# A change to a kernel

A Trainium2 kernel in raw Bass. Each change is traced through the code before it is run; then its result is given, and at the end why.

## The inputs

From the reference program:

~~~python
kernel_name = 'mk_adj_resnorm_d2_adj_r2_afcbfd'
_drawn_inputs = setup_inputs
def setup_inputs(seed: int=0):
    np.random.seed(seed)
    _w = jnp.asarray
    def _rec_inputs():
        import jax
        import jax.numpy as jnp
        _gk = jax.random.key(seed)
        x = -0.0002928 + 1 * jax.random.normal(jax.random.fold_in(_gk, 1), (8, 1024, 128), jnp.float32)
        _a = jax.random.bernoulli(jax.random.fold_in(_gk, 2), 0.0078125, (8, 1024, 1024))
        _a = jnp.logical_or(_a, jnp.swapaxes(_a, -1, -2))
        _a = jnp.logical_or(_a, jnp.eye(1024, dtype=bool))
        adj = _a.astype(jnp.int32)
        return (x, adj)
    x, adj = _rec_inputs()
    def _L0_gnn_setup():
        import jax, jax.numpy as jnp
        import numpy as np
        UNITS = 128
        NUM_HEADS = 8
        HEAD_DIM = UNITS // NUM_HEADS
        B, N = (8, 1024)
        key = jax.random.key(seed)
        ks = jax.random.split(key, 7)
        node_features = jax.random.normal(ks[0], (B, N, UNITS), dtype=jnp.float32)
        adjacency_matrix = jax.random.randint(ks[1], (B, N, N), 0, 2, dtype=jnp.int32)
        s = 1.0 / np.sqrt(UNITS)
        Wq = jax.random.normal(ks[2], (UNITS, UNITS), dtype=jnp.float32) * s
        Wk = jax.random.normal(ks[3], (UNITS, UNITS), dtype=jnp.float32) * s
        Wv = jax.random.normal(ks[4], (UNITS, UNITS), dtype=jnp.float32) * s
        Wo = jax.random.normal(ks[5], (UNITS, UNITS), dtype=jnp.float32) * s
        bo = jnp.zeros((UNITS,), dtype=jnp.float32)
        return {'node_features': node_features, 'adjacency_matrix': adjacency_matrix, 'Wq': Wq, 'Wk': Wk, 'Wv': Wv, 'Wo': Wo, 'bo': bo}
    _L0_gnn_all = _L0_gnn_setup()
    _L0_gnn_in = {k: v for k, v in _L0_gnn_all.items() if k in ('Wq', 'Wk', 'Wv', 'Wo', 'bo')}
    del _L0_gnn_all
    def _L1_gnn_setup():
        import jax, jax.numpy as jnp
        import numpy as np
        B, S, DIN, DOUT = (8, 1024, 128, 128)
        ALPHA = 0.2
        NEG = -9000000000000000.0
        key = jax.random.key(seed)
        k1, k2, k3, k4 = jax.random.split(key, 4)
        x = jax.random.normal(k1, (B, S, DIN), dtype=jnp.float32)
        adj = jax.random.randint(k2, (B, S, S), 0, 2, dtype=jnp.int32)
        limW = float(np.sqrt(6.0 / (DIN + DOUT)))
        lima = float(np.sqrt(6.0 / (2 * DOUT + 1)))
        W = jax.random.uniform(k3, (DOUT, DIN), jnp.float32, -limW, limW)
        a = jax.random.uniform(k4, (1, 2 * DOUT), jnp.float32, -lima, lima)
        return {'x': x, 'adj': adj, 'W': W, 'a': a}
    _L1_gnn_all = _L1_gnn_setup()
    _L1_gnn_in = {k: v for k, v in _L1_gnn_all.items() if k in ('W', 'a')}
    del _L1_gnn_all
    return {'x': x, 'adj': adj, 'L0_gnn_Wq': _L0_gnn_in['Wq'], 'L0_gnn_Wk': _L0_gnn_in['Wk'], 'L0_gnn_Wv': _L0_gnn_in['Wv'], 'L0_gnn_Wo': _L0_gnn_in['Wo'], 'L0_gnn_bo': _L0_gnn_in['bo'], 'L1_gnn_W': _L1_gnn_in['W'], 'L1_gnn_a': _L1_gnn_in['a']}
def setup_inputs(seed=0):
    import zlib
    import numpy as np
    out = dict(_drawn_inputs(seed))
    spreads = {'L0_gnn_bo': (0.0, 0.1)}
    factors = {}
    for name, (base, spread) in spreads.items():
        noise = np.random.default_rng([zlib.crc32(name.encode()), seed]).standard_normal(out[name].shape)
        drawn = base * np.exp(spread * noise) if base else spread * noise
        out[name] = jnp.asarray(drawn.astype(out[name].dtype))
    for name, factor in factors.items():
        out[name] = (out[name] * factor).astype(out[name].dtype)
    return out
~~~

## The kernel

This version passes the check below. Parts that the changes do not touch are left out, as marked.

~~~python
from contextlib import ExitStack
import concourse.bass as bass
from concourse import mybir
ALU = mybir.AluOpType
ACT = mybir.ActivationFunctionType
F32 = mybir.dt.float32
BF16 = mybir.dt.bfloat16
F16 = mybir.dt.float16
I32 = mybir.dt.int32
AX_X = mybir.AxisListType.X
EPS = 1e-5
ALPHA = 0.2
BIG = 2.0 ** 30
FLOOR = -1.0e8
NEG_STEP = 4
KPART = (0, 0, 1, 1, 0, 2)
QPART = (0, 1, 0, 1, 2, 0)
BLOCKS = len(KPART)
UNITS = 64
PAIRED = 12
MASKED_BY = ("ssss" "sssm" "ssss" "ssss"
             "ssmm" "msms" "ssmm" "mssm"
             "sssm" "smsm" "sssm" "ssmm"
             "mssm" "ssdm" "mssm" "sssm")
SP_AT = {
    2: [("xT", 1)], 16: [("raw5", 0)], 17: [("raw6", 0)], 19: [("raw7", 0)],
    23: [("raw0", 1)], 26: [("partsq", 1)],
    30: [("partsk", 1), ("shift", 1)], 31: [("raw1", 1)], 35: [("stackq", 1)], 37: [("stackk", 1)],
    38: [("stackr", 1)], 40: [("store0", -2)], 42: [("x", 0), ("raw2", 1)], 51: [("raw3", 1)], 52: [("raw4", 1)],
    55: [("store1", -2)],
}
PE_AT = {
    0: [("out0", -2)], 3: [("out7", -2)], 6: [("out4", -2)], 7: [("ctx0", -1)], 9: [("out6", -2)], 10: [("out3", -2)],
    11: [("ctx1", -1)], 14: [("out1", -2), ("ctxT", -1)], 15: [("out2", -2)], 17: [("wo", -1), ("out5", -2)],
    19: [("q", 1)], 22: [("k", 1)], 27: [("x1T", -1)], 30: [("cc", 1)], 32: [("h0", -1)], 35: [("fi", -1)],
    39: [("h1", -1)], 62: [("v0", 1)], 63: [("v1", 1)],
}
ACT_AT = {
    2: [("mask1", 0), ("acc2", -1)], 4: [("acc3", -1)], 8: [("mask2", 0)], 12: [("mask3", 0)], 14: [("ctxT", -1)],
    15: [("mask4", 0)], 17: [("mask5", 0)], 19: [("q", 1), ("mask6", 0)], 22: [("k", 1)], 24: [("mask7", 0)],
    26: [("x1T", -1)], 30: [("cc", 1)], 32: [("h0", -1)], 34: [("acc0", 0)], 35: [("fi", -1)], 36: [("acc1", 0)], 39: [("h1", -1)],
    62: [("v0", 1)], 63: [("v1", 1), ("mask0", 1)],
}
POOL_AT = {
    6: [("pow1", -1)], 17: [("pow3", -2)], 22: [("pow2", -2), ("hsum", -1)], 51: [("residual", 0)],
}
DVE_AT = {
    1: [("out7", -2)], 5: [("out4", -2)], 7: [("ctx0", -1)], 9: [("out6", -2), ("out3", -2)], 10: [("ctx1", -1)],
    12: [("out1", -2)], 14: [("out2", -2)], 16: [("wo", -1), ("out5", -2), ("stats1", -1)], 17: [("aggr1", -1)],
    18: [("stats3", -2), ("q0", 1)], 21: [("k0", 1), ("norm1", -1)], 25: [("aggr3", -2)],
    26: [("stats2", -2)], 27: [("cc", 1)], 32: [("xsum", 1)], 34: [("aggr2", -2), ("keep0", -1), ("keep1", -1)],
    35: [("atts0", -1)], 38: [("atts1", -1)], 42: [("atts2", -1)], 45: [("atts3", -1)],
    46: [("atts4", -1)], 54: [("atts5", -1)], 56: [("atts6", -1), ("norm2", -2)], 58: [("atts7", -1)],
    59: [("norm3", -2)], 62: [("out0", -1)],
}
CONTEXT_AFTER = 6
QPARTS = (0, 0, 1)
KPARTS = (0, 1, 0)
GROWN = 2.0 ** 11
SHIFT_GROWN = 2.0 ** 7
OFFSET_BITS = -70
EXPONENT = 40.0
FARTHEST = 60.0
def jobs_at(table, b, pos, batches):
    return [(name, b + off) for name, off in table.get(pos, []) if 0 <= b + off < batches]
def context_at(b, pos, batches):
    me, n = (b, pos - CONTEXT_AFTER) if pos >= CONTEXT_AFTER else (b - 1, pos + UNITS - CONTEXT_AFTER)
    return (me, n // 2) if n % 2 == 0 and 0 <= me < batches else None
def unit_at(u):
    c, n = divmod(u, UNITS // 2)
    t, p = divmod(n, 4)
    return c, t, p
def ring_plan(batches):
    uses = []
    for b in range(-1, batches + 2):
        for pos in range(UNITS):
            if 0 <= b < batches:
                uses.append(("unit", b, pos))
            uses += [(name, me, 0) for name, me in jobs_at(PE_AT, b, pos, batches)
                     if not (me == batches - 1 and name[:3] == "out")]
    slot = {use: i % 3 for i, use in enumerate(uses)}
    holder = {use: uses[i - 3] if i >= 3 else None for i, use in enumerate(uses)}
    return slot, holder, uses[-3:]
def masked_count(b, u):
    return b * (UNITS - MASKED_BY.count("m")) + u + 1 - MASKED_BY[:u + 1].count("m")
def build_fast(nc, sems, needed, x, xT, adjT, Wq, Wk, Wv, Wo, bo, W, a, out):
    B, N, D = x.shape
    H = 8
    HD = D // H
    T = N // 128
    HALF = N // 2
    HG = 4
    NG = H // HG
    CONTEXTS = UNITS // 2
    QW = N // 4
    SCALE = 1.0 / float(HD) ** 0.5
    PAIRS = H // 2
    KROWS = len(KPARTS) * HD
    SROWS = KROWS + 1
    HW = D + 2
    VW = 32
    NORM_WEIGHT = 0.5078125
    TINY = 2.0 ** OFFSET_BITS
    X1_NORM = 1.001 * float(D) ** 0.5
    HIGHEST = X1_NORM * ((1.0 - ALPHA) ** 2 + 1.0) ** 0.5
    WIDEST = X1_NORM * ((1.0 - ALPHA) ** 2 + (1.0 + ALPHA) ** 2) ** 0.5
    STACK_DMAS = 6
    SUMS = 2 * VW + 1
    RAW = 2
    LAST_LAG = 3
    slot, holder, last_uses = ring_plan(B)
    with ExitStack() as ctx:
        def sb(name, shape, dt):
            return ctx.enter_context(nc.sbuf_tensor(name, shape, dt))
        def sem(name):
            return sems.enter_context(nc.semaphore(name))
        slots = [ctx.enter_context(nc.psum_tensor(f"slot{i}", [128, N], F32)) for i in range(3)]
        acc = ctx.enter_context(nc.psum_tensor("acc", [128, N], F32))
        ident = sb("ident", [128, 128], F32)
        ones = sb("ones", [128, 128], F32)
        same = sb("same", [128, 128], BF16)
# ... lines 122 to 143 left out
        masks = [sb(f"mask{i}", [128, T, N], BF16) for i in range(2)]
        qst = [sb(f"qst{i}", [128, PAIRS, N], F16) for i in range(2)]
        kst = [sb(f"kst{i}", [128, PAIRS, N], F16) for i in range(2)]
        vst = [sb(f"vst{i}", [128, T, H, HD + 1], F32) for i in range(2)]
# ... lines 148 to 176 left out
        w_of = turn1[:, D:2 * D]
        dencol = turn1[:, 2 * D:3 * D].rearrange("p (h w) -> p h w", h=HG)
        ctxT = [sb(f"ctxT{g}", [128, N], F32)[:] for g in range(NG)]
        ctxn = turn1[:].rearrange("p (t d) -> p t d", t=T)
        x1T = turn1[:]
        ctxnT = turn2
        fi_all = turn2
        partmem = atts[:, 2:4].rearrange("p q t n -> p (q t n)")
        parts = [[partmem.bitcast(F16)[:, (2 * s + i) * N:(2 * s + i + 1) * N] for i in range(2)] for s in range(2)]
        squares = [partmem.bitcast(BF16)[:, (4 + s) * N:(5 + s) * N] for s in range(2)]
        q_scratch = nc.dram_tensor("q_scratch", [H, 3, HD, N], F16, kind="Internal").ap()
        k_scratch = nc.dram_tensor("k_scratch", [H, 3, HD, N], F16, kind="Internal").ap()
        flag_scratch = nc.dram_tensor("flag_scratch", [1, 128], I32, kind="Internal").ap()
        shift_scratch = nc.dram_tensor("shift_scratch", [H, N], F16, kind="Internal").ap()
        PSUM_JOBS = ["q", "k", "cc", "v0", "v1", "ctx0", "ctx1", "ctxT", "wo", "x1T", "h0", "h1", "fi",
                     *[f"out{k}" for k in range(T)]]
        full = {j: sem(f"{j}_full") for j in ["unit", *PSUM_JOBS]}
        taken = {j: sem(f"{j}_taken") for j in PSUM_JOBS}
        exp_done = sem("exp_done")
        masked = sem("masked")
        contexts_done = sem("contexts_done")
        acc_read = [sem(f"acc{g}_read") for g in range(NG)]
        wqk_in = sem("wqk_in")
        consts_in = sem("consts_in")
        bo_in = sem("bo_in")
        consts_made = sem("consts_made")
        setup_mm = sem("setup_mm")
        setup_copied = sem("setup_copied")
        usq_made = sem("usq_made")
        unorm_mm = sem("unorm_mm")
        unorm_made = sem("unorm_made")
        uroot_made = sem("uroot_made")
        bound_made = sem("bound_made")
        xT_in = sem("xT_in")
        x_in = sem("x_in")
        xb_made = sem("xb_made")
        raw_in = [sem(f"raw{i}_in") for i in range(RAW)]
        masks_made = sem("masks_made")
        part0_made = sem("part0_made")
        parts_out = [sem("q_parts_out"), sem("k_parts_out")]
        kmax_made = sem("kmax_made")
        worst_made = sem("worst_made")
        shift_out = sem("shift_out")
# ... lines 220 to 233 left out
        pool_step = sem("pool_step")
        def slot_of(name, me, u=0):
            return slots[slot[name, me, u]]
        def free_for(name, me, u=0):
            was = holder[name, me, u]
            if was is None:
                return exp_done, 0
            return released(*was)
        def released(job, b, n):
            if job != "unit":
                return taken[job], b + 1
            if MASKED_BY[n] == "d":
                return masked, masked_count(b, n)
            return exp_done, b * UNITS + n + 1
        def attention_of(me, k):
            if me == B - 1:
                return [*slots, acc][k // 2][:, k % 2 * HALF:k % 2 * HALF + D + 1]
            return slot_of(f"out{k}", me)[:, 0:D + 1]
        def weights_of(b, u):
            return weights[:, (b * UNITS + u) % PAIRED]
        def reused(b, u):
            return (b * UNITS + u - PAIRED) // 2 + 1
        block = ctx.enter_context(nc.Block())
        bo_row = bo.rearrange("(o d) -> o d", o=1)
        @block.sync
        def _(sp):
            def load_xT(b):
                if b > 0:
                    for name in ("q", "k", "v0", "v1"):
                        sp.wait_ge(full[name], b)
                    sp.wait_ge(xsum_made, b)
                sp.dma_start(xT_sb[:], xT[b]).then_inc(xT_in, 16)
            def load_x(b):
                if b > 0:
                    sp.wait_ge(x1_made, b)
                sp.dma_start(x_sb[:], x[b].rearrange("(t p) d -> p t d", p=128)).then_inc(x_in, 16)
            def load_raw(b, t):
                if b * T + t >= RAW:
                    sp.wait_ge(masks_made, b * T + t - RAW + 1)
                sp.dma_start(raw[t % RAW][:], adjT[b, t * 128:(t + 1) * 128, :]).then_inc(raw_in[t % RAW], 16)
            def send_parts(b, s):
                if b > 0:
                    sp.wait_ge(stack_in[(b - 1) % 2], ((b - 1) // 2 + 1) * 16 * STACK_DMAS)
                sp.wait_ge(taken["qk"[s]], b + 1)
                for r, i in enumerate(QPARTS if s == 0 else KPARTS):
                    sp.dma_start((q_scratch if s == 0 else k_scratch)[:, r], parts[s][i]).then_inc(parts_out[s], 16)
            def send_shift(b):
                if b > 0:
                    sp.wait_ge(stack_in[(b - 1) % 2], ((b - 1) // 2 + 1) * 16 * STACK_DMAS)
                sp.wait_ge(taken["cc"], b + 1)
                sp.dma_start(shift_scratch, negshift[:]).then_inc(shift_out, 16)
            def load_stack(b, what):
                i = b % 2
                if b > 1:
                    sp.wait_ge(full["unit"], (b - 1) * UNITS)
                if what == "q":
                    sp.wait_ge(parts_out[0], (b + 1) * 48)
# ... lines 291 to 296 left out
                for j in range(2):
# ... lines 298 to 301 left out
                    else:
                        scratch = (q_scratch if what == "q" else k_scratch).rearrange("(p j) i d n -> j (i d) p n", j=2)
                        to = (qst if what == "q" else kst)[i]
                        sp.dma_start(to[at:at + KROWS], scratch[j]).then_inc(stack_in[i], 16)
            def store(b, k):
                sp.wait_ge(y_made[k], b + 1)
                tt = slice(4 * k, 4 * k + 4)
                sp.dma_start(out[b].rearrange("(t p) d -> p t d", p=128)[:, tt], x1[b % 2][:, tt]).then_inc(out_done[b % 2], 16)
# ... lines 310 to 324 left out
            def send_flags():
                sp.wait_ge(too_far_made, 1)
                sp.dma_start(flag_scratch.rearrange("o h -> h o"), too_far[:]).then_inc(flags_out, 16)
                sp.wait_ge(flags_out, 16)
                sp.dma_start(too_far_row[:], flag_scratch).then_inc(flags_in, 16)
# ... lines 330 to 340 left out
                    for name, me in jobs_at(SP_AT, b, pos, B):
                        if not (b == -1 and name in ("xT", "raw0", "raw1")):
                            job(name, me)
                    if b == B - 1 and pos == UNITS - 1:
                        send_flags()
            for i in range(2):
                sp.wait_ge(out_done[i], 32 * len(range(i, B, 2)))
        @block.tensor
        def _(pe):
            kw = dict(start=True, stop=True)
            def unit(b, u):
                c, t, p = unit_at(u)
                ps = slot_of("unit", b, u)
                cols = slice(c * HALF, (c + 1) * HALF)
                if b == 0 and u == 0:
                    pe.wait_ge(consts_made, 2)
                if u == 0:
                    pe.wait_ge(stack_in[b % 2], (b // 2 + 1) * 16 * STACK_DMAS)
                pe.wait_ge(*free_for("unit", b, u))
                by_pe = MASKED_BY[u] == "m"
                for j in range(2):
                    rows = slice(64 * j, 64 * j + SROWS)
                    mm = pe.matmul(ps[:, j * HALF:(j + 1) * HALF], kst[b % 2][rows, p, t * 128:(t + 1) * 128],
                                   qst[b % 2][rows, p, cols], start=True, stop=not by_pe)
                if by_pe:
                    pe.wait_ge(masks_made, b * T + t + 1)
                    for j in range(2):
                        to = slice(j * HALF, (j + 1) * HALF)
                        if u % 2 == 0:
                            for i in range(4):
                                rows = slice(VW * i, VW * (i + 1))
                                mm = pe.matmul(ps[rows, to], same[:, rows], masks[b % 2][:, t, cols], start=False, stop=True)
                        else:
                            mm = pe.matmul(ps[:, to], same[:], masks[b % 2][:, t, cols], start=False, stop=True)
                mm.then_inc(full["unit"], 1)
            def context(b, n):
                c, t, p = unit_at(2 * n)
                g = p // 2
                by = MASKED_BY[2 * n:2 * n + 2]
                if "m" in by:
                    pe.wait_ge(exp_done, b * UNITS + 2 * n + by.rindex("m") + 1)
                if by != "mm":
                    pe.wait_ge(masked, masked_count(b, 2 * n + 1))
                if t == 0:
                    pe.wait_ge(acc_read[g], 2 * b + c)
                    pe.wait_ge(taken["v0"], b + 1)
                    pe.wait_ge(taken["v1"], b + 1)
                    if b == 0 and c == 0 and g == 0:
                        pe.wait_ge(unorm_made, 1)
                bank = slice(g * HALF, (g + 1) * HALF)
                for i in range(HG):
                    mm = pe.matmul(acc[VW * i:VW * i + HD + 1, bank], vst[b % 2][:, t, g * HG + i],
                                   weights_of(b, 2 * n + i // 2)[:, i % 2 * HALF:i % 2 * HALF + HALF],
                                   start=(t == 0), stop=(t == T - 1))
                mm.then_inc(contexts_done, 1)
            def att_of(j, k):
                return atts[:, k // 2, j, k % 2 * 128:k % 2 * 128 + 128]
            begun = []
            def last_outs(me):
                for g in range(NG):
                    pe.wait_ge(acc_read[g], 2 * B)
                for use in last_uses:
                    pe.wait_ge(*released(*use))
                def add_keys(j, first):
                    pe.wait_ge(atts_made, me * T + j + 1)
                    for k in range(first, first + 4):
                        pe.matmul(attention_of(me, k), att_of(j, k), hst[:, j, 1:D + 2], start=(j == 0), stop=False)
                    if j == T - 1:
                        pe.wait_ge(hsum_split, me + 1)
                        for k in range(first, first + 4):
                            pe.matmul(attention_of(me, k), pick[:], hparts[:], start=False,
                                      stop=True).then_inc(full[f"out{k}"], 1)
                for j in range(T + LAST_LAG):
                    if j < T:
                        add_keys(j, 0)
                    if j >= LAST_LAG:
                        add_keys(j - LAST_LAG, 4)
            def job(name, me):
                if name[:3] == "out":
# ... lines 420 to 429 left out
                    for j in range(T):
                        pe.matmul(to, att_of(j, k), hst[:, j, 1:D + 2], start=(j == 0), stop=False)
                    pe.matmul(to, pick[:], hparts[:], start=False, stop=True).then_inc(full[name], 1)
                    return
                ps = slot_of(name, me)
# ... lines 435 to 462 left out
                elif name in ("ctx0", "ctx1"):
                    for g in range(NG):
                        pe.wait_ge(acc_read[g], 2 * me + int(name[3]) + 1)
                    for t in range(4):
                        for g in range(NG):
# ... lines 468 to 470 left out
                elif name == "ctxT":
                    for t in range(T):
                        if t % 4 == 0:
                            pe.wait_ge(taken[f"ctx{t // 4}"], me + 1)
                        mm = pe.transpose(ps[:, t * 128:(t + 1) * 128], ctxn[:, t], ident[:])
                elif name == "wo":
                    pe.wait_ge(taken["ctxT"], me + 1)
                    for t in range(T):
                        mm = pe.matmul(ps[:, t * 128:(t + 1) * 128], ctxnT[:, t * 128:(t + 1) * 128], wo[:], **kw)
# ... lines 480 to 485 left out
                elif name in ("h0", "h1"):
                    if me == B - 1 and name == "h0":
                        keep_busy(ps, 5)
                    pe.wait_ge(taken["x1T"], me + 1)
                    for t in range(4):
                        u = 4 * int(name[1]) + t
# ... lines 492 to 496 left out
                elif name == "fi":
                    pe.wait_ge(taken["x1T"], me + 1)
                    for c in range(2):
                        cols = slice(c * HALF, (c + 1) * HALF)
                        mm = pe.matmul(ps[:, cols], uwide[:], x1T[:, cols], **kw)
                mm.then_inc(full[name], 1)
            def fold_second_layer():
                pe.wait_ge(consts_in, 64)
                pe.wait_ge(consts_made, 2)
                for c in range(2):
                    pe.matmul(acc[:, c * HALF:(c + 1) * HALF], ident[:], turn2[:, c * HALF:(c + 1) * HALF], **kw)
                pe.transpose(acc[:, 0:D], w_of, ident[:])
                pe.matmul(acc[:, D:D + 2], w_of, acol[:], **kw)
                pe.matmul(acc[:, 256:256 + D], w_of, awide, **kw)
                mm = pe.matmul(acc[:, 386:387], dencol.rearrange("p h w -> p (h w)"), ones[:, 0:1], **kw)
                mm.then_inc(setup_mm, 1)
            def keep_busy(to, times):
                for _ in range(times):
                    pe.matmul(to[:, 0:HALF], same[:], masks[(B - 2) % 2][:, 0, 0:HALF], **kw)
# ... lines 516 to 518 left out
            for b in range(-1, B + 2):
                for pos in range(UNITS):
# ... lines 521 to 528 left out
                    if b == -1 and pos == UNITS - 1:
                        pe.wait_ge(usq_made, 1)
                        pe.matmul(acc[:, 384:386], ones[:], usq[:], **kw).then_inc(unorm_mm, 1)
        @block.scalar
        def _(act):
            def exp_unit(b, u):
                ps = slot_of("unit", b, u)
                act.wait_ge(full["unit"], b * UNITS + u + 1)
                if MASKED_BY[u] == "d":
                    to = ps[:]
                else:
                    if b * UNITS + u >= PAIRED:
                        act.wait_ge(contexts_done, reused(b, u))
                    to = weights_of(b, u)
                act.activation(to, ps[:], ACT.Exp, scale=SCALE / GROWN ** 2).then_inc(exp_done, 1)
            def make_mask(b, t):
                if b > 1:
                    act.wait_ge(atts_made, (b - 1) * T)
                m = t % RAW
                act.wait_ge(raw_in[m], (b * (T // RAW) + t // RAW + 1) * 16)
                act.activation(masks[b % 2][:, t], raw[m][:], ACT.Relu, bias=cutoff[:], scale=-BIG).then_inc(masks_made, 1)
            def read_acc(b, k):
                c, g = divmod(k, 2)
                act.wait_ge(contexts_done, b * CONTEXTS + (c + 1) * CONTEXTS // 2 - 1 + g)
                act.wait_ge(taken["v1"], b + 1)
                act.wait_ge(full[f"ctx{c}"], b)
                act.activation(ctxT[g][:, c * HALF:(c + 1) * HALF], acc[:, g * HALF:(g + 1) * HALF],
                               ACT.Identity, bias=vbias[b % 2][:, g:g + 1]).then_inc(acc_read[g], 1)
            def job(name, me):
                if name[:3] == "acc":
                    read_acc(me, int(name[3]))
                    return
                if name[:4] == "mask":
                    make_mask(me, int(name[4]))
                    return
                ps = slot_of(name, me)
                act.wait_ge(full[name], me + 1)
                if name in ("q", "k"):
                    if me > 2:
                        for t in range(4, T):
                            act.wait_ge(full[f"out{t}"], me - 2)
                    s = "qk".index(name)
                    act.activation(parts[s][0], ps[:], ACT.Copy, scale=GROWN)
                    act.activation(squares[s], ps[:], ACT.Square).then_inc(part0_made, 1)
                    return
# ... lines 574 to 577 left out
                elif name in ("v0", "v1"):
                    tt = slice(4 * int(name[1]), 4 * int(name[1]) + 4)
                    if me > 1:
                        act.wait_ge(contexts_done, (me - 1) * CONTEXTS)
                    ins = act.activation(vst[me % 2][:, tt, :, 0:HD],
                                         ps[:, 0:HALF].rearrange("p (t h d) -> p t h d", t=4, h=H), ACT.Copy)
                    if name == "v1":
                        if me > 1:
                            for g in range(NG):
                                act.wait_ge(acc_read[g], 2 * (me - 1))
                        act.wait_ge(unorm_made, 1)
                        ins = act.activation(vbias[me % 2][:], ps[:, HALF:HALF + NG], ACT.Identity, bias=denbias[:], scale=TINY)
                elif name == "ctxT":
# ... lines 591 to 615 left out
                elif name == "fi":
                    act.wait_ge(full["wo"], me + 1)
                    act.wait_ge(bound_made, 1)
                    ins = act.activation(fi_all[:], ps[:], ACT.Exp, bias=bound[:])
                ins.then_inc(taken[name], 1)
            def copy_folded():
                act.wait_ge(setup_mm, 1)
                act.activation(wh[:, 0:D], acc[:, 0:D], ACT.Copy)
                act.activation(wh[:, D:D + 1], acc[:, D + 1:D + 2], ACT.Copy, scale=ALPHA - 1.0)
                act.activation(wh[:, D + 1:D + 2], acc[:, D + 1:D + 2], ACT.Copy)
                act.activation(ucol[:], acc[:, D:D + 2], ACT.Copy)
                act.activation(uwide[:], acc[:, 256:256 + D], ACT.Copy, scale=1.0 - ALPHA).then_inc(setup_copied, 1)
            for b in range(-1, B + 2):
                for pos in range(UNITS):
# ... lines 630 to 636 left out
        def _(pool):
            chain = {"n": 6}
            def link(ins):
                chain["n"] += 1
                ins.then_inc(pool_step, 1)
                pool.wait_ge(pool_step, chain["n"])
# ... lines 643 to 649 left out
            pool.affine_select(out=headsum[:], in_=headsum[:], compare_op=ALU.is_ge, fill=0.0, base=0,
                               pattern=[[-HD, VW]], channel_multiplier=1).then_inc(pool_step, 1)
            pool.wait_ge(pool_step, 3)
            pool.affine_select(out=headsum[:], in_=headsum[:], compare_op=ALU.is_ge, fill=0.0, base=HD - 1,
                               pattern=[[HD, VW]], channel_multiplier=-1).then_inc(pool_step, 1)
            pool.wait_ge(pool_step, 4)
            pool.affine_select(out=same[:], in_=same[:], compare_op=ALU.is_equal, fill=0.0, base=0,
# ... lines 657 to 665 left out
            pool.memset(kst[0][:], GROWN ** 2 / SHIFT_GROWN)
            pool.memset(kst[1][:], GROWN ** 2 / SHIFT_GROWN).then_inc(consts_made, 1)
            def inverse_root(b, k):
                i, tt = (0, slice(0, T)) if k == 0 else (1, slice(4 * k - 4, 4 * k))
                pool.wait_ge(vareps_made[k], b + 1)
                pool.tensor_tensor(rstd[i][:, tt], vareps[i][:, tt], exponent[:, tt], ALU.pow).then_inc(rstd_made[k], 1)
            def split_sum(b):
                pool.wait_ge(taken["h1"], b + 1)
                for t in range(T):
                    pool.wait_ge(full[f"out{t}"], b)
                second, third = slice(VW, 2 * VW), slice(2 * VW, SUMS)
                link(pool.tensor_copy(hparts[:, 1:D + 1], hsum[:]))
                link(pool.tensor_tensor(hrest, hsum[:], hparts[:, 1:D + 1], ALU.subtract))
                link(pool.tensor_copy(hparts[second, 1:D + 1], hrest[second]))
                link(pool.tensor_copy(hparts[third, 1:D + 1], hrest[third]))
                pool.tensor_tensor(hparts[third, 1:D + 1], hrest[third], hparts[third, 1:D + 1],
                                   ALU.subtract).then_inc(hsum_split, 1)
                pool.wait_ge(hsum_split, b + 1)
            def residual(b):
                pool.wait_ge(x_in, (b + 1) * 16)
                pool.tensor_tensor(x_sb[:], x_sb[:], bo_all[:].unsqueeze(1).to_broadcast([128, T, D]),
                                   ALU.add).then_inc(xb_made, 1)
            def job(name, me):
                if name == "hsum":
                    split_sum(me)
                elif name[:3] == "pow":
                    inverse_root(me, int(name[3]) - 1)
                else:
                    residual(me)
            pool.wait_ge(bo_in, 16)
            pool.wait_ge(unorm_made, 1)
            pool.wait_ge(pool_step, 5)
            pool.tensor_tensor(uroot[:], unorm[:], half[:], ALU.pow).then_inc(uroot_made, 1)
# ... lines 699 to 703 left out
        def _(dve):
            chain = {"n": 0}
            def link(ins):
                chain["n"] += 1
                ins.then_inc(dve_step, 1)
                dve.wait_ge(dve_step, chain["n"])
            def mask_unit(b, u):
                c, t, p = unit_at(u)
                to = weights_of(b, u)
                dve.wait_ge(masks_made, b * T + t + 1)
                dve.wait_ge(exp_done, b * UNITS + u + 1)
                if MASKED_BY[u] == "s":
                    at = to
                else:
                    if b * UNITS + u >= PAIRED:
                        dve.wait_ge(contexts_done, reused(b, u))
                    at = slot_of("unit", b, u)[:]
                dve.scalar_tensor_tensor(out=to.rearrange("p (j n) -> p j n", j=2),
                                         in0=masks[b % 2][:, t, c * HALF:(c + 1) * HALF].unsqueeze(1).to_broadcast([128, 2, HALF]),
                                         scalar=0.0, in1=at.rearrange("p (j n) -> p j n", j=2), op0=ALU.is_equal,
                                         op1=ALU.mult).then_inc(masked, 1)
            def sum_atts(b, j):
                if j == 0:
                    dve.wait_ge(parts_out[0], min(b + 3, B) * 48)
                    dve.wait_ge(parts_out[1], min(b + 3, B) * 48)
                    dve.wait_ge(full["cc"], min(b + 3, B))
                    for t in range(T):
                        dve.wait_ge(full[f"out{t}"], b)
                    dve.wait_ge(taken["fi"], b + 1)
                if j % 4 == 0:
                    dve.wait_ge(taken[f"h{j // 4}"], b + 1)
                dve.scalar_tensor_tensor(out=atts[:, :, j, :], in0=fi_all[:].rearrange("p (q n) -> p q n", q=4),
                                         scalar=hst[:, j, 0:1],
                                         in1=masks[b % 2][:, j].rearrange("p (q n) -> p q n", q=4), op0=ALU.max,
                                         op1=ALU.mult).then_inc(atts_made, 1)
            def keep_mask(b, k):
                dve.wait_ge(exp_done, (b + 1) * UNITS)
                at = masks[b % 2][:, 4 * k:4 * k + 4]
                link(dve.tensor_scalar(at, at, 0.0, None, ALU.is_equal))
            def make_mask(b, t):
                if b > 1:
                    dve.wait_ge(atts_made, (b - 1) * T)
                m = t % RAW
                dve.wait_ge(raw_in[m], (b * (T // RAW) + t // RAW + 1) * 16)
                dve.tensor_scalar(masks[b % 2][:, t], raw[m][:], 0, BIG, ALU.is_le, ALU.mult).then_inc(masks_made, 1)
            def split(b, s):
                name = "qk"[s]
                dve.wait_ge(full[name], b + 1)
                dve.wait_ge(part0_made, 2 * b + s + 1)
                if b > 2:
                    for t in range(4, T):
                        dve.wait_ge(full[f"out{t}"], b - 2)
                dve.scalar_tensor_tensor(out=parts[s][1], in0=slot_of(name, b)[:], scalar=GROWN, in1=parts[s][0],
                                         op0=ALU.mult, op1=ALU.subtract).then_inc(taken[name], 1)
            def divide_contexts(b, k):
                name = f"ctx{k}"
                dve.wait_ge(full[name], b + 1)
                view = slot_of(name, b)[:].rearrange("p (t h d) -> p t h d", t=4, h=H)
                tt = slice(4 * k, 4 * k + 4)
                dve.wait_ge(full["h0"], b)
                dve.wait_ge(full["h1"], b)
                dve.wait_ge(full["fi"], b)
                link(dve.reciprocal(rden[:, tt], view[:, :, :, HD]))
                dve.tensor_tensor(ctxn[:, tt].rearrange("p t (h d) -> p t h d", h=H), view[:, :, :, 0:HD],
                                  rden[:, tt].unsqueeze(3).to_broadcast([128, 4, H, HD]), ALU.mult).then_inc(taken[name], 1)
            def layer_norm_stats(i, tt, src):
                for t in tt:
                    ins = dve.bn_stats(stats[i][:, t], src[:, t])
                link(ins)
            def layer_norm_aggr(i, k, tt):
                dve.memset(carrier[:], 0.0)
                for t in tt:
                    ins = dve.bn_aggr(meanvar[i][:, t], stats[i][:, t])
                link(ins)
                at = slice(tt[0], tt[-1] + 1)
                dve.tensor_scalar(vareps[i][:, at], meanvar[i][:, at, 1], EPS, None, ALU.add).then_inc(vareps_made[k], 1)
            def normalise(b, i, k, tt, src, dst, done):
                dve.wait_ge(rstd_made[k], b + 1)
                for t in tt:
                    ins = dve.tensor_scalar(dst[:, t], src[:, t], meanvar[i][:, t, 0:1], rstd[i][:, t:t + 1],
                                            ALU.subtract, ALU.mult)
                ins.then_inc(done, 1)
            def add_residual(b):
                dve.wait_ge(full["wo"], b + 1)
                dve.wait_ge(xb_made, b + 1)
                dve.tensor_tensor(y[:].rearrange("p t d -> p (t d)"), slot_of("wo", b)[:],
                                  x_sb[:].rearrange("p t d -> p (t d)"), ALU.add).then_inc(taken["wo"], 1)
                dve.wait_ge(taken["wo"], b + 1)
            def add_attention(b, k):
                name = f"out{k}"
                dve.wait_ge(full[name], b + 1)
                ps = attention_of(b, k)
                link(dve.reciprocal(rout[:, k:k + 1], ps[:, 0:1]))
                dve.scalar_tensor_tensor(out=x1[b % 2][:, k], in0=ps[:, 1:D + 1], scalar=rout[:, k:k + 1],
                                         in1=x1[b % 2][:, k], op0=ALU.mult, op1=ALU.add).then_inc(taken[name], 1)
            def job(name, me):
                if name[:4] == "mask":
                    make_mask(me, int(name[4]))
                elif name == "xsum":
                    dve.wait_ge(xT_in, (me + 1) * 16)
                    dve.wait_ge(full["v1"], me)
                    dve.tensor_reduce(xsum[:], xT_sb[:], AX_X, ALU.add).then_inc(xsum_made, 1)
                elif name in ("q0", "k0"):
                    split(me, "qk".index(name[0]))
                elif name == "cc":
                    dve.wait_ge(full["cc"], me + 1)
                    dve.wait_ge(taken["cc"], me)
                    link(dve.tensor_reduce(widest[:], slot_of("cc", me)[0:2 * VW], AX_X, ALU.max))
                    dve.tensor_scalar(negkmax[:], widest[VW:VW + H], -SHIFT_GROWN, SHIFT_GROWN * EXPONENT / SCALE, ALU.mult, ALU.add).then_inc(kmax_made, 1)
                    dve.wait_ge(kmax_made, me + 1)
                    dve.scalar_tensor_tensor(out=worst[:, me:me + 1], in0=widest[0:H], scalar=-SHIFT_GROWN, in1=negkmax[:],
# ... lines 815 to 831 left out
                elif name[:5] == "stats":
                    k = int(name[5]) - 2
                    for t in range(4 * k, 4 * k + 4):
                        dve.wait_ge(taken[f"out{t}"], me + 1)
                    layer_norm_stats(1, range(4 * k, 4 * k + 4), x1[me % 2])
                elif name[:4] == "aggr":
# ... lines 838 to 844 left out
            SECOND_NORM = ("stats2", "aggr2", "norm2", "stats3", "aggr3", "norm3")
            def last_rows():
                for k in range(2):
                    for t in range(4 * k, 4 * k + 4):
                        job(f"out{t}", B - 1)
                    job(f"stats{k + 2}", B - 1)
                    job(f"aggr{k + 2}", B - 1)
                for k in range(2):
                    job(f"norm{k + 2}", B - 1)
            def find_too_far():
                dve.wait_ge(worst_made, B)
                link(dve.tensor_reduce(worst[:, B:B + 1], worst[:, 0:B], AX_X, ALU.min))
                link(dve.tensor_scalar(worst[:, B:B + 1], worst[:, B:B + 1], 1.0 / SHIFT_GROWN,
                                       2.0 * (FARTHEST - EXPONENT / SCALE / 2.0), ALU.mult, ALU.add))
                link(dve.tensor_tensor(margin[0:H], margin[0:H], worst[:, B:B + 1], ALU.min))
                dve.tensor_scalar(too_far[:], margin[:], 0.0, None, ALU.is_lt).then_inc(too_far_made, 1)
            dve.memset(dencol, 0.0)
            dve.memset(wvpad[:], 0.0)
# ... lines 863 to 868 left out
            def spread_weights():
                dve.wait_ge(consts_in, 64)
                dve.tensor_copy(wvpad[:, :, :, 0:HD], wv[:].rearrange("p (g h d) -> p g h d", g=NG, h=HG))
                dve.tensor_copy(awide, acol[:, 0:1].to_broadcast([D, D])).then_inc(consts_made, 1)
            def square_folded():
                dve.wait_ge(setup_copied, 1)
                dve.tensor_tensor(usq[:], ucol[:], ucol[:], ALU.mult).then_inc(usq_made, 1)
            def read_folded():
                dve.wait_ge(unorm_mm, 1)
                dve.tensor_reduce(unorm[:], acc[:, 384:386], AX_X, ALU.add)
                dve.tensor_copy(denbias[:], acc[:, 386:387]).then_inc(unorm_made, 1)
            def bound_logits():
                dve.wait_ge(uroot_made, 1)
                dve.tensor_scalar(bound[:], uroot[:], -HIGHEST / 2.0, EXPONENT / 2.0, ALU.mult, ALU.add)
                dve.tensor_scalar(margin[:], uroot[:], -WIDEST, FARTHEST, ALU.mult, ALU.add).then_inc(bound_made, 1)
                dve.wait_ge(bound_made, 1)
# ... lines 885 to 905 left out
def build_exact(nc, sems, needed, x, xT, adj, adjT, Wq, Wk, Wv, Wo, bo, W, a, out):
    B, N, D = x.shape
    H = 8
    HD = D // H
    T = N // 128
    HALF = N // 2
    CH = T // 2
    HG = 4
    NG = H // HG
    SCALE = 1.0 / float(HD) ** 0.5
    KROWS = BLOCKS * HD
    SROWS = KROWS + 3
    HW = D + 3
    VW = 32
    with ExitStack() as ctx:
        def sb(name, shape, dt):
            return ctx.enter_context(nc.sbuf_tensor(f"exact_{name}", shape, dt))
        def sem(name):
            return sems.enter_context(nc.semaphore(f"exact_{name}"))
        slots = [ctx.enter_context(nc.psum_tensor(f"exact_slot{i}", [128, N], F32)) for i in range(3)]
        acc = ctx.enter_context(nc.psum_tensor("exact_acc", [128, N], F32))
# ... lines 927 to 950 left out
        qst = sb("qst", [SROWS, H, N], BF16)
        kst = sb("kst", [SROWS, H, N], BF16)
        vst = sb("vst", [128, T, H, VW], F32)
# ... lines 954 to 959 left out
        ctxT = sb("ctxT", [128, NG, N], F32)
# ... lines 961 to 968 left out
        x1T = sb("x1T", [D, N], F32)
# ... lines 970 to 981 left out
        scratch = nc.dram_tensor("exact_parts_scratch", [2, 3, H, HD, N], BF16, kind="Internal").ap()
        negscratch = nc.dram_tensor("exact_neg_scratch", [3, H * T, 128], BF16, kind="Internal").ap()
# ... lines 984 to 994 left out
        def free_for(b, job):
            return slot_free[slot_of[job]], b * uses[slot_of[job]] + use_of[job]
        def full(b, job):
            return slot_full[slot_of[job]], b * uses[slot_of[job]] + use_of[job] + 1
        def read_by(b, job):
            return slot_free[slot_of[job]], b * uses[slot_of[job]] + use_of[job] + 1
        def alone(eng, at):
            eng.memset(carrier[:, at:at + 1], 0.0)
# ... lines 1003 to 1020 left out
        acc_read = sem("acc_read")
# ... lines 1022 to 1035 left out
        DVE_STEPS = 46
        SETUP_STEPS = 1
# ... lines 1038 to 1040 left out
        def _(sp):
            run = sp.value_load(needed[:], min_val=0, max_val=1)
            with sp.If(run > 0):
# ... lines 1044 to 1048 left out
                def batch(b):
# ... lines 1050 to 1068 left out
                    for r in range(BLOCKS):
                        rows = slice(r * HD, (r + 1) * HD)
                        sp.dma_start(qst[rows], scratch[0, QPART[r]].rearrange("h d n -> d h n")).then_inc(stacks_in, 16)
                        sp.dma_start(kst[rows], scratch[1, KPART[r]].rearrange("h d n -> d h n")).then_inc(stacks_in, 16)
                    sp.wait_ge(negparts_made, b + 1)
                    for i in range(3):
# ... lines 1075 to 1085 left out
        def _(pe):
            run = pe.value_load(needed[:], min_val=0, max_val=1)
            with pe.If(run > 0):
# ... lines 1089 to 1095 left out
                def batch(b):
# ... lines 1097 to 1133 left out
                    def scores(g, t, i):
                        h = g * HG + i
                        job = ("unit", g, t, i)
                        pe.wait_ge(*free_for(b, job))
                        ps = slots[slot_of[job]]
                        for c in range(2):
                            cols = slice(c * HALF, (c + 1) * HALF)
                            pe.matmul(ps[:, cols], identb[:], biasT[:, t, cols], start=True, stop=False)
                            mm = pe.matmul(ps[:, cols], kst[:, h, t * 128:(t + 1) * 128], qst[:, h, cols],
                                           start=False, stop=True)
                        mm.then_inc(slot_full[slot_of[job]], 1)
                    def context(g, t):
                        quad = g * T + t
                        for i in range(HG):
                            pe.wait_ge(*read_by(b, ("unit", g, t, i)))
                        if t == 0:
                            pe.wait_ge(acc_read, b * NG + g)
                        for c in range(2):
                            cols = slice(c * HALF, (c + 1) * HALF)
                            for i in range(HG):
                                mm = pe.matmul(acc[VW * i:VW * (i + 1), cols], vst[:, t, g * HG + i],
                                               weights[:, (HG * quad + i) % 8, cols],
                                               start=(t == 0), stop=(t == T - 1))
                        mm.then_inc(units_used, HG)
                    quads = [(g, t) for g in range(NG) for t in range(T)]
                    for n, (g, t) in enumerate(quads):
# ... lines 1160 to 1338 left out
                def link(ins):
                    steps[0] += 1
                    ins.then_inc(dve_step, 1)
                    dve.wait_ge(dve_step, base[0] + steps[0])
# ... lines 1343 to 1499 left out
def kernel(x, adj, L0_gnn_Wq, L0_gnn_Wk, L0_gnn_Wv, L0_gnn_Wo, L0_gnn_bo, L1_gnn_W, L1_gnn_a):
# ... lines 1501 to 1513 left out
    for name, v in ins.items():
        arrays[f"in_{name}"] = v
        args.append(nc.dram_tensor(f"in_{name}", v.shape, mybir.dt.from_np(v.dtype), kind="ExternalInput").ap())
    args.append(nc.dram_tensor("out_0", x.shape, F32, kind="ExternalOutput").ap())
    x_, xT, adj_, adjT, *rest = args
    with ExitStack() as outer:
        needed = outer.enter_context(nc.sbuf_tensor("needed", [1, 1], I32))
# ... lines 1521 to 1525 left out
~~~

## The check

Each version is built for the chip and then run in the instruction-level simulator with its race detector on. The run must end, and the outputs must be finite and agree with the reference within bounds. A version can fail by a data race, a semaphore race, a deadlock, NaN or inf, wrong values, a read of memory that it has not written, or a refusal by the build. The simulator fills memory that was never written with NaN and refuses most reads of bytes that still belong to an earlier tile.

## Change 1, to the kernel above

~~~diff
--- before.py
+++ after.py
@@ -36,9 +36,9 @@
     39: [("h1", -1)], 62: [("v0", 1)], 63: [("v1", 1)],
 }
 ACT_AT = {
-    2: [("mask1", 0), ("acc2", -1)], 4: [("acc3", -1)], 8: [("mask2", 0)], 12: [("mask3", 0)], 14: [("ctxT", -1)],
+    2: [("mask1", 0), ("acc2", -1), ("acc3", -1)], 8: [("mask2", 0)], 12: [("mask3", 0)], 14: [("ctxT", -1)],
     15: [("mask4", 0)], 17: [("mask5", 0)], 19: [("q", 1), ("mask6", 0)], 22: [("k", 1)], 24: [("mask7", 0)],
-    26: [("x1T", -1)], 30: [("cc", 1)], 32: [("h0", -1)], 34: [("acc0", 0)], 35: [("fi", -1)], 36: [("acc1", 0)], 39: [("h1", -1)],
+    26: [("x1T", -1)], 30: [("cc", 1)], 32: [("h0", -1)], 35: [("fi", -1), ("acc0", 0), ("acc1", 0)], 39: [("h1", -1)],
     62: [("v0", 1)], 63: [("v1", 1), ("mask0", 1)],
 }
 POOL_AT = {
@@ -53,7 +53,7 @@
     46: [("atts4", -1)], 54: [("atts5", -1)], 56: [("atts6", -1), ("norm2", -2)], 58: [("atts7", -1)],
     59: [("norm3", -2)], 62: [("out0", -1)],
 }
-CONTEXT_AFTER = 6
+CONTEXT_AFTER = 8
 QPARTS = (0, 0, 1)
 KPARTS = (0, 1, 0)
 GROWN = 2.0 ** 11
@@ -65,7 +65,7 @@
     return [(name, b + off) for name, off in table.get(pos, []) if 0 <= b + off < batches]
 def context_at(b, pos, batches):
     me, n = (b, pos - CONTEXT_AFTER) if pos >= CONTEXT_AFTER else (b - 1, pos + UNITS - CONTEXT_AFTER)
-    return (me, n // 2) if n % 2 == 0 and 0 <= me < batches else None
+    return (me, n // 4, n % 4 // 2) if n % 2 == 0 and 0 <= me < batches else None
 def unit_at(u):
     c, n = divmod(u, UNITS // 2)
     t, p = divmod(n, 4)
@@ -83,6 +83,8 @@
     return slot, holder, uses[-3:]
 def masked_count(b, u):
     return b * (UNITS - MASKED_BY.count("m")) + u + 1 - MASKED_BY[:u + 1].count("m")
+def added_count(b, u):
+    return b * MASKED_BY.count("m") + MASKED_BY[:u + 1].count("m")
 def build_fast(nc, sems, needed, x, xT, adjT, Wq, Wk, Wv, Wo, bo, W, a, out):
     B, N, D = x.shape
     H = 8
@@ -92,6 +94,7 @@
     HG = 4
     NG = H // HG
     CONTEXTS = UNITS // 2
+    ROWS = 64
     QW = N // 4
     SCALE = 1.0 / float(HD) ** 0.5
     PAIRS = H // 2
@@ -195,6 +198,7 @@
         exp_done = sem("exp_done")
         masked = sem("masked")
         contexts_done = sem("contexts_done")
+        scored = sem("scored")
         acc_read = [sem(f"acc{g}_read") for g in range(NG)]
         wqk_in = sem("wqk_in")
         consts_in = sem("consts_in")
@@ -252,7 +256,7 @@
         def weights_of(b, u):
             return weights[:, (b * UNITS + u) % PAIRED]
         def reused(b, u):
-            return (b * UNITS + u - PAIRED) // 2 + 1
+            return 2 * ((b * UNITS + u - PAIRED) // 4 + 1)
         block = ctx.enter_context(nc.Block())
         bo_row = bo.rearrange("(o d) -> o d", o=1)
         @block.sync
@@ -359,39 +363,48 @@
                 pe.wait_ge(*free_for("unit", b, u))
                 by_pe = MASKED_BY[u] == "m"
                 for j in range(2):
-                    rows = slice(64 * j, 64 * j + SROWS)
-                    mm = pe.matmul(ps[:, j * HALF:(j + 1) * HALF], kst[b % 2][rows, p, t * 128:(t + 1) * 128],
-                                   qst[b % 2][rows, p, cols], start=True, stop=not by_pe)
+                    rows = slice(ROWS * j, ROWS * j + SROWS)
+                    for i in range(4):
+                        keys = slice(t * 128 + VW * i, t * 128 + VW * (i + 1))
+                        mm = pe.matmul(ps[VW * i:VW * (i + 1), j * HALF:(j + 1) * HALF], kst[b % 2][rows, p, keys],
+                                       qst[b % 2][rows, p, cols], start=True, stop=not by_pe)
                 if by_pe:
+                    mm.then_inc(scored, 1)
                     pe.wait_ge(masks_made, b * T + t + 1)
-                    for j in range(2):
-                        to = slice(j * HALF, (j + 1) * HALF)
-                        if u % 2 == 0:
-                            for i in range(4):
-                                rows = slice(VW * i, VW * (i + 1))
-                                mm = pe.matmul(ps[rows, to], same[:, rows], masks[b % 2][:, t, cols], start=False, stop=True)
-                        else:
-                            mm = pe.matmul(ps[:, to], same[:], masks[b % 2][:, t, cols], start=False, stop=True)
+                    for j, head in ((0, 0), (1, 1), (1, 0), (0, 1)):
+                        if (j, head) == (1, 0):
+                            pe.wait_ge(scored, added_count(b, u))
+                        rows = slice(ROWS * j, ROWS * (j + 1))
+                        for i in (2 * j, 2 * j + 1):
+                            part = slice(VW * i, VW * (i + 1))
+                            mm = pe.matmul(ps[part, head * HALF:(head + 1) * HALF], same[rows, part],
+                                           masks[b % 2][rows, t, cols], start=False, stop=True)
                 mm.then_inc(full["unit"], 1)
-            def context(b, n):
-                c, t, p = unit_at(2 * n)
-                g = p // 2
-                by = MASKED_BY[2 * n:2 * n + 2]
-                if "m" in by:
-                    pe.wait_ge(exp_done, b * UNITS + 2 * n + by.rindex("m") + 1)
-                if by != "mm":
-                    pe.wait_ge(masked, masked_count(b, 2 * n + 1))
-                if t == 0:
-                    pe.wait_ge(acc_read[g], 2 * b + c)
-                    pe.wait_ge(taken["v0"], b + 1)
-                    pe.wait_ge(taken["v1"], b + 1)
-                    if b == 0 and c == 0 and g == 0:
-                        pe.wait_ge(unorm_made, 1)
-                bank = slice(g * HALF, (g + 1) * HALF)
-                for i in range(HG):
-                    mm = pe.matmul(acc[VW * i:VW * i + HD + 1, bank], vst[b % 2][:, t, g * HG + i],
-                                   weights_of(b, 2 * n + i // 2)[:, i % 2 * HALF:i % 2 * HALF + HALF],
-                                   start=(t == 0), stop=(t == T - 1))
+            def context(b, n, crossed):
+                c, t, _ = unit_at(4 * n)
+                if not crossed:
+                    by = MASKED_BY[4 * n:4 * n + 4]
+                    if "m" in by:
+                        pe.wait_ge(exp_done, b * UNITS + 4 * n + by.rindex("m") + 1)
+                    if by != "mmmm":
+                        pe.wait_ge(masked, masked_count(b, 4 * n + 3))
+                    if t == 0:
+                        for g in range(NG):
+                            pe.wait_ge(acc_read[g], 2 * b + c)
+                        if c == 0:
+                            pe.wait_ge(taken["v0"], b + 1)
+                            pe.wait_ge(taken["v1"], b + 1)
+                            if b == 0:
+                                pe.wait_ge(unorm_made, 1)
+                if 2 * n + crossed > 0 or b > 0:
+                    pe.wait_ge(contexts_done, b * CONTEXTS + 2 * n + crossed)
+                for g in range(NG):
+                    j = g ^ crossed
+                    rows = slice(ROWS * j, ROWS * (j + 1))
+                    for i in range(HG):
+                        mm = pe.matmul(acc[VW * i:VW * i + HD + 1, g * HALF:(g + 1) * HALF], vst[b % 2][rows, t, g * HG + i],
+                                       weights_of(b, 4 * n + 2 * g + i // 2)[rows, i % 2 * HALF:i % 2 * HALF + HALF],
+                                       start=(t == 0 and not crossed), stop=(t == T - 1 and crossed == 1))
                 mm.then_inc(contexts_done, 1)
             def att_of(j, k):
                 return atts[:, k // 2, j, k % 2 * 128:k % 2 * 128 + 128]
@@ -549,7 +562,7 @@
                 act.activation(masks[b % 2][:, t], raw[m][:], ACT.Relu, bias=cutoff[:], scale=-BIG).then_inc(masks_made, 1)
             def read_acc(b, k):
                 c, g = divmod(k, 2)
-                act.wait_ge(contexts_done, b * CONTEXTS + (c + 1) * CONTEXTS // 2 - 1 + g)
+                act.wait_ge(contexts_done, b * CONTEXTS + (c + 1) * CONTEXTS // 2)
                 act.wait_ge(taken["v1"], b + 1)
                 act.wait_ge(full[f"ctx{c}"], b)
                 act.activation(ctxT[g][:, c * HALF:(c + 1) * HALF], acc[:, g * HALF:(g + 1) * HALF],
~~~

### Trace

1. Hunks in order.
 - `ACT_AT`: acc2 and acc3 both at position 2 (acc3 was at 4). acc0 and acc1 move to 35, behind `fi` (they were at 34 and 36).
 - `CONTEXT_AFTER` 6 to 8; `context_at` yields (batch, quad, crossed).
 - New `added_count`, `ROWS = 64` and semaphore `scored`.
 - `reused` counts quads, two increments each.
 - `unit`: scores in 32-key pieces, mask additions in 64-row pieces, one wait on `scored`.
 - `context`: takes a quad of units and half the key rows per PSUM bank of `acc`, crossed on the second call; new wait on `contexts_done`.
 - `read_acc` waits for all contexts of the half.

2. Do the additions still cover every score? The pairs (0,0), (1,1), (1,0), (0,1) with pieces 2j and 2j+1 give each of two banks all four quadrants once. For j=1, i=2: `same[64:128, 64:96]` against mask rows 64-127. The `is_equal` select named for `same` has its pattern left out; with a diagonal, the nonzero rows of columns 64-95 are rows 64-95, inside the slice. Scores use `start=True` per quadrant and additions `start=False`, so accumulation bits are right.

3. Do two row tiles meet in one bank and quadrant? Scores j=0 write bank 0 from rows 0-48; j=1 write bank 1 from rows 64-112. Additions (0,0) and (1,1) keep their bank's row tile. (1,0) changes tile in bank 0 quadrants 2-3, after `pe.wait_ge(scored, added_count(b, u))`. For u=7 (second "m" is at u=18, the first is u=7) the count is 1, and `scored` has been raised once, by the last score matmul. The Trainium skill says matmuls complete in program order, so earlier scores have landed too. (0,0) and (1,0) may overlap in one bank in different quadrants: the skill quotes a vendor rule by bank, while its measured collision is by bank and quadrant. That leaves a small open risk.

4. Are context sums complete? For n=0: g=0 reads units 0 and 1, g=1 units 2 and 3, with p=0..3, matching heads 0..7. Uncrossed j=g, crossed j=1-g, so both row halves are added. `start` is true only for t=0 uncrossed. The quad n=7 has t=7, and crossed sets `stop`. Sixteen quads times two calls is 32 = `CONTEXTS`.

5. Tile changes in `acc`: each call waits `contexts_done >= b*32 + 2n + crossed`, which is exactly the number of earlier calls (n=0 crossed: 1; b=1, n=0: 32). That orders bank 0 rows 0-63 before rows 64-127. Setup use of `acc` precedes `unorm_made`. Dropping the v waits for c=1 loses nothing, since c=0 on the same queue took them.

6. Weights ring of 12: u=12 gives `2*(0//4+1)` = 2, both calls of quad 0; u=15 also 2; u=16 gives 4. Quad 0's calls sit at positions 8 and 10, before unit 12. Input waits: `masked_count(b, 4n+3)` covers the non-"m" units and `exp_done` the last "m". Overwriting is closed by `reused`.

7. Now the moved reads: can ACT reach them without stopping PE? The loops of PE and ACT are left out; tables and the `ring_plan` order (unit, then jobs) indicate unit `pos` and jobs at `pos`. In the old version, context 30 sat at position 2 and 31 at 4, the very positions of acc2 and acc3. In the new one quad 15 is at index 68 and 70, i.e. positions 4 and 6 of the next batch.

8. First half: acc0 at 35 waits for `b*32+16`, raised by quad 7 crossed at PE position 38. Ring for b≥1: unit 34, unit 35, fi, unit 36, unit 37, unit 38. Holders: 36 waits for unit 34, 37 for unit 35, 38 for fi. `fi` precedes acc0 in the list, so with exp 35 before the jobs PE reaches 38 and the wait is met. For b=0 (no fi) unit 38 waits for unit 35: also met.

9. Second half, b=2: ACT at position 2 runs acc2 for batch 1, waiting `contexts_done >= 32+32 = 64`. That last increment is quad 15 crossed at PE position 6. Ring entries: unit 0, out0, unit 1, unit 2, unit 3, out7, unit 4, unit 5, unit 6. Holders: unit 3 waits for out0, out7 for unit 1, unit 4 for unit 2, unit 5 for unit 3. `MASKED_BY[3]` is "s", so unit 5 waits `exp_done >= 2*64 + 4`. Exp 3 belongs to ACT position 3, behind acc2 on the same in-order queue.

10. So PE stands at unit 5 (position 5) before the crossed context at position 6, while ACT stands in acc2 at position 2 before exp 3. Could anything else raise either semaphore? `contexts_done` is raised only in `context`, `exp_done` only in `exp_unit`. No DVE or Pool progress helps. For b=1 there are no out jobs: unit 5 waits for unit 2, which is met, but unit 6 waits for unit 3, so the cycle closes one batch sooner if PE issues the unit before the context at a position.

11. Could the left-out ACT loop save it? Only if it exps unit 3 before the jobs of position 2, one position ahead of its table. Nothing printed shows such a lead. If jobs come before the exp, the stall is earlier still.

12. Weighing: the data path, counts and row-tile waits hold; the same-bank overlap in step 3 is only a possibility. The acc2 read placed four positions before its last context exceeds what a three-slot ring with out0 and out7 in it allows, and stops PE and ACT on every schedule under the evident loop order. The forecast is a deadlock, at the turn into batch 1 or batch 2.

Verdict before the run: it deadlocks (chance of passing: 27 in 100).

### Result

The version deadlocked.

~~~text
DeadlockException: Deadlock detected!
simulate(): machine quiescent with 42 timeline(s) still parked — deadlock:
  core 0 I-11232: parked on SemWait { wait: SyncWait { sync_type: semaphore, id: 145, ant_name: Some("contexts_done"), wait_mode: sem_ge_imm, wait_value: Some(32), wait_reg: None }, receive_overhead_ns: 4 }
  core 0 I-133: parked on SemWait { wait: SyncWait { sync_type: semaphore, id: 165, ant_name: Some("masks_made"), wait_mode: sem_ge_imm, wait_value: Some(11), wait_reg: None }, receive_overhead_ns: 0 }
  core 0 I-13404: parked on SemWait { wait: SyncWait { sync_type: semaphore, id: 176, ant_name: Some("vareps0_made"), wait_mode: sem_ge_imm, wait_value: Some(1), wait_reg: None }, receive_overhead_ns: 35 }
  core 0 I-13813: parked on SemWait { wait: SyncWait { sync_type: semaphore, id: 143, ant_name: Some("exp_done"), wait_mode: sem_ge_imm, wait_value: Some(68), wait_reg: None }, receive_overhead_ns: 7 }
  core 0 I-1717: parked on SemWait { wait: SyncWait { sync_type: semaphore, id: 143, ant_name: Some("exp_done"), wait_mode: sem_ge_imm, wait_value: Some(68), wait_reg: None }, receive_overhead_ns: 29 }
[cut]
~~~

## Trying a fix

Steps 9 and 10 found this fault, in the batch 1 form: contexts_done 32 belongs to acc2 of batch 0 at ACT position 2; one exp_done 68 fits PE's unit 6 awaiting unit 3, the other DVE's `mask_unit`. The message is cut; both reads must follow quad 15's position 6.

~~~diff
--- before.py
+++ after.py
@@ -37,5 +37,5 @@
 }
 ACT_AT = {
-    2: [("mask1", 0), ("acc2", -1), ("acc3", -1)], 8: [("mask2", 0)], 12: [("mask3", 0)], 14: [("ctxT", -1)],
+    2: [("mask1", 0)], 6: [("acc2", -1), ("acc3", -1)], 8: [("mask2", 0)], 12: [("mask3", 0)], 14: [("ctxT", -1)],
     15: [("mask4", 0)], 17: [("mask5", 0)], 19: [("q", 1), ("mask6", 0)], 22: [("k", 1)], 24: [("mask7", 0)],
     26: [("x1T", -1)], 30: [("cc", 1)], 32: [("h0", -1)], 35: [("fi", -1), ("acc0", 0), ("acc1", 0)], 39: [("h1", -1)],
~~~

At ACT position 6, exps 3 to 5 are already issued, so units 5 and 6 and even out4 get slots and quad 15 can finish. PE first needs the reads at position 8, and ctx1 at 11. The reads at 35 stay: unit 38 waits for unit 35 or fi, both ahead of acc0. Remaining risk: a race hidden by the deadlock, chiefly the additions of different row tiles in one bank. Counts and space are unchanged, so passing is likely. Chance of passing: 82 in 100.

The patched version passed the check.

The run confirms that the stall is gone and that no race or wrong value stood behind it in the simulator; the patched version was not run on a chip. It cures the fault and keeps the quads and halves; only the reads come later. "both reads must follow quad 15's position 6" is false: by the ring's holders, position 4, with exps 3 and 4 ahead of it, would do. The order of exp before jobs is inferred, not printed.

## Why change 1 failed

A wait on an in-order queue may count only increments that need nothing queued behind it. The rule comes from the code: ACT issues its exps and its `acc` reads on one queue, and `free_for` makes PE's slots depend on those exps. With `CONTEXT_AFTER = 8` and whole quads, the last context of a batch moved past the slots that ACT could release from position 2.

In the original kernel that position was safe because acc2 asked for 31, met by the context at position 2; acc3 at 4 asked for the one at 4.

A chip would hang too (not run): the Trainium skill gives ScalarE a strict FIFO and names unsatisfiable waits as a cause of hangs.

The trace in hindsight. Step 10 decided it, with "unit 6 waits for unit 3, so the cycle closes one batch sooner".

At the stall, b = 1, neither out0 nor out7 is in the ring, and units alone close the cycle; the batch 2 form that step 9 follows is not reached.

Steps 7 and 11 rested on left-out loops. PE stopped at unit 6 fits exp before jobs; the other order would stop unit 5 at 67. Step 8's finding on acc0 needs the same order, and the patched version, which keeps those reads at 35, agrees with it.

Step 3's overlap doubt stays: the patched version has the same lines, and a simulator pass does not settle it for the chip.

To carry over. When a change delays the increments that an in-order engine's wait counts, raises the count or moves the wait earlier, find the position of the last increment counted, and check that the producer's waits up to there need nothing queued behind that wait.
